# A change to a kernel

A Trainium2 kernel in raw Bass. Each change is traced through the code before it is run; then its result is given, and at the end why.

## The inputs

From the reference program:

~~~python
kernel_name = 'mk_audio_tower_d1_tok_audfeat512_r4_6cce78'
~~~

The reference program's inputs, by name, type and shape:

~~~text
x: float32 [64, 750, 128]
L0_tok_W: float32 [128, 2048]
L0_tok_b: float32 [128]
L0_attn_gamma: float32 [128]
L0_attn_beta: float32 [128]
L0_attn_wq1: float32 [512, 128]
L0_attn_wqd: float32 [512, 3]
L0_attn_wk1: float32 [512, 128]
L0_attn_wkd: float32 [512, 3]
L0_attn_wv1: float32 [512, 128]
L0_attn_wvd: float32 [512, 3]
L0_attn_wout: float32 [128, 512]
L0_ffn_gate_weight: float32 [16, 128]
L0_ffn_w1: float32 [16, 512, 128]
L0_ffn_w2: float32 [16, 128, 512]
~~~

## The kernel

This version passes the check below. Parts that the changes do not touch are left out, as marked.

~~~python
from contextlib import ExitStack
import concourse.bass as bass
from concourse import mybir
F32 = mybir.dt.float32
F32R = mybir.dt.float32r
BF16 = mybir.dt.bfloat16
I32 = mybir.dt.int32
U32 = mybir.dt.uint32
ALU = mybir.AluOpType
ACT = mybir.ActivationFunctionType
AXX = mybir.AxisListType.X
B, T, D = 64, 750, 128
P, S = 16, 8
NT = 93
MR = NT + 1
H, DH = 8, 64
E, F = 16, 512
EPS = 1e-5
GB = 4
# ... lines 20 to 23 left out
GT = GB * NT
QB = H * DH // 128
NBLK = 3 * QB
# ... lines 27 to 35 left out
ESTRIDE = 32
C_IOTA, C_BASE, C_TILE, C_BLK, C_REP, C_END = 0, E, 2 * E, 2 * E + 1, 2 * E + 1 + GB, 2 * E + 1 + GB + 128
def build(nc, x, w_tok, b_tok, gamma, beta, wq, wk, wv, cq, ck, cv, w_out, w_gate, w1, w2,
# ... lines 39 to 41 left out
    with ctx:
        def sb(name, shape, dt=F32):
            return ctx.enter_context(nc.sbuf_tensor(name, shape, dt))
        def sem(name):
            return ctx.enter_context(nc.semaphore(name))
# ... lines 47 to 49 left out
        taps = sb("taps", [D, NBLK, 3])
        wout = sb("wout", [128, QB, D])
        wgate = sb("wgate", [D, E])
        w1s = sb("w1s", [D, E * F])
        ident = sb("ident", [128, 128])
        bias = sb("bias", [NT, 2, GT], BF16)
        ident16 = sb("ident16", [128, 128], BF16)
# ... lines 57 to 61 left out
        tokT = sb("tokT", [D, GT])
        resid = sb("resid", [NT, B * D])
# ... lines 64 to 69 left out
        xn = sb("xn", [NT, GB, D])
        xnT = sb("xnT", [D, GT])
        qkv = [sb(f"qkv{u}", [128, NBLK, GB, NT]) for u in range(2)]
        early = qkv[1][:].rearrange("p k b n -> p (k b n)")
        bias32, tri32 = early[:NT, 0:2 * GT], early[:NT, 2 * GT:2 * GT + NT]
# ... lines 75 to 86 stand in the diff
        veps2 = sb("veps2", [NT, GB])
        rstd2 = sb("rstd2", [NT, GB])
        nmean2 = sb("nmean2", [NT, GB])
        shift2 = sb("shift2", [NT, GB])
        hn = [sb(f"hn{u}", [NT, GB, D]) for u in range(2)]
        hnT = sb("hnT", [D, GT])
# ... lines 93 to 108 left out
        rw = sb("rw", [NT, GB, ESTRIDE])
# ... lines 110 to 122 left out
        OUT_ROWS = ((0, 80), (80, NT))
        AHEAD = 3
        late = [qkv[u][:].rearrange("p k b n -> p (k b n)") for u in range(2)]
# ... lines 126 to 135 left out
        with ExitStack() as phase1:
            def split_sb(name, shape):
                return tuple(phase1.enter_context(nc.sbuf_tensor(f"{name}_{part}", shape, F32R)) for part in ("hi", "lo"))
# ... lines 139 to 141 left out
            wqkv_hi, wqkv_lo = split_sb("wqkv", [D, NBLK, 128])
            xnT_hi, xnT_lo = zip(*(split_sb(f"xnT{u}", [D, GT]) for u in range(2)))
# ... lines 144 to 149 left out
        tab = spare[0:1, 500:500 + 2 * 128].bitcast(I32)
        ntl, mine, tend, past, pastt, invc = (spare[:, 400 + k * E:400 + (k + 1) * E] for k in range(6))
        psTP = ctx.enter_context(nc.psum_tensor("psTP", [128, 4, 512], F32))
        psSO = ctx.enter_context(nc.psum_tensor("psSO", [128, 4, 512], F32))
        psTok, psP, psV = psTP[:, 0, :], [psTP[:, 1, :], psTP[:, 2, :]], psTP[:, 3, :]
# ... lines 155 to 162 stand in the diff
        psOut = [psX4[:NT, :, :] for psX4 in psMix]
        psX = [psS[:, 0, :], psS[:, 1, :], psV, psTok]
        psUp = [psO[:, 0, :], psO[:, 1, :], psP[0], psP[1]]
        x_in = [sem(f"x_in{u}") for u in range(2)]
        small_in, attn_w_in, proj_w_in, expert_w_in, zero_tile_out = (
            sem("small_in"), sem("attn_w_in"), sem("proj_w_in"), sem("expert_w_in"), sem("zero_tile_out"))
        tok_w_in = [sem(f"tok_w_in{s}") for s in range(GB)]
        late_w_in = sem("late_w_in")
# ... lines 171 to 179 stand in the diff
            sem("ln_stat"), sem("ln_mv"), sem("ln_veps"), sem("ln_nmean"), sem("ln_rstd"), sem("ln_shift"), sem("xn_ready"))
        xnT_tr, xnT_evac, xnT_hi_done, xnT_lo_done = (
# ... lines 182 to 192 stand in the diff
        hnT_tr, hnT_evac, gate_mm, logit_copy, top_done, topi_done, idxf_done = (
            sem("hnT_tr"), sem("hnT_evac"), sem("gate_mm"), sem("logit_copy"), sem("top_done"),
            sem("topi_done"), sem("idxf_done"))
        hot_done, mask_done, gap_done, egap_done, wden_done, w0_done, w1_done = (
            sem("hot_done"), sem("mask_done"), sem("gap_done"), sem("egap_done"), sem("wden_done"),
            sem("w0_done"), sem("w1_done"))
        rank_mm, pos_done, base_done, sel_done, slotf_done, slot_done, wsel_done, rw_done = (
            sem("rank_mm"), sem("pos_done"), sem("base_done"), sem("sel_done"), sem("slotf_done"), sem("slot_done"),
            sem("wsel_done"), sem("rw_done"))
        rwT_tr, rwT_evac = sem("rwT_tr"), sem("rwT_evac")
        scattered = [sem(f"scattered{u}") for u in range(2)]
        dve_step, tcol_ready, table_mm, table_ready, tail_ready, tails_out = (
            sem("dve_step"), sem("tcol_ready"), sem("table_mm"), sem("table_ready"), sem("tail_ready"), sem("tails_out"))
        early_step, early_tcol, early_mm, early_table = (
            sem("early_step"), sem("early_tcol"), sem("early_mm"), sem("early_table"))
        xs_in = [sem(f"xs_in{k}") for k in range(NR)]
        xs_early = [sem(f"xs_early{k}") for k in range(NRE)]
        xs_tr, xs_evac, up_mm, silu_done, sum_mm = (
            sem("xs_tr"), sem("xs_evac"), sem("up_mm"), sem("silu_done"), sem("sum_mm"))
        w_dve_ready, w_act_ready, tile_sum, part_tr, part_evac, mean_ready, down_mm, y_evac, y_rep, ymix_ready = (
            sem("w_dve_ready"), sem("w_act_ready"), sem("tile_sum"), sem("part_tr"), sem("part_evac"), sem("mean_ready"),
            sem("down_mm"), sem("y_evac"), sem("y_rep"), sem("ymix_ready"))
        mean_zero, mix_mm, out_add = sem("mean_zero"), sem("mix_mm"), sem("out_add")
        out_done = [sem(f"out_done{p}") for p in range(2)]
        iota = misc[:NT, C_IOTA:C_IOTA + E]
        def heads(psum, width):
            return psum[:NT, :, 0:4 * width].rearrange("p a (h c) -> p a h c", c=width)
        def wait(eng, s, value):
            if isinstance(value, int) and value <= 0:
                return
            eng.wait_ge(s, value)
        passed = sem("passed")
        def wait_apart(eng, s, value):
            wait(eng, s, value)
            if not isinstance(value, int):
                eng.sem_inc(passed, 1)
        class Stage:
            def more(self, t, s):
                return not isinstance(t, int) or t * GB + s + 1 < NPIECE
# ... lines 232 to 247 left out
        def fetch_tiles(eng, first):
            eng.wait_ge(table_ready, 1)
            for u in range(2):
                eng.wait_ge(scattered[u], 16 * B)
# ... lines 252 to 299 left out
        def store(eng, part):
            lo, hi = OUT_ROWS[part]
# ... lines 302 to 309 left out
        def _(sp):
            def load(q, u):
                sp.dma_start(x_raw[u][:, :], x[:, bass.ds(q * PIECE, PIECE)]).then_inc(x_in[u], 16)
# ... lines 313 to 327 left out
            for dst, src in ((bias32[:, :], c_bias), (tri32[:, :], c_tri), (wout[:, :, :], w_out), (wgate[:, :], w_gate)):
                sp.dma_start(dst, src).then_inc(attn_w_in, 16)
# ... lines 330 to 335 left out
            sp.wait_ge(zeros_ready, 1)
            sp.dma_start(rows[E * CAP:ROWS, :], zeros[:, :]).then_inc(zero_tile_out, 16)
            fetch_early(sp, 0, NRE)
            sp.wait_ge(proj_mm, NG * NBLK)
# ... lines 340 to 347 left out
        def _(pe):
# ... lines 349 to 352 left out
            def tok_taps(t, s, first, count):
                if first == 0:
                    pe.wait_ge(x_lo_done, t * GB + (s + 1))
                    if isinstance(t, int) and t == 0:
                        pe.wait_ge(wtok_lo_done, s + 1)
                        pe.wait_ge(pads_ready, 4)
                    if s == 0:
                        wait(pe, tok_evac, t)
                for j in range(first, first + count):
                    at = (j // 2) * GM + j % 2
                    mm = split_product(psTok[:, 0:GM], wtok_hi[:, s, j, :], wtok_lo[:, s, j, :],
                                       x_hi[s % 2][:, at:at + GM], x_lo[s % 2][:, at:at + GM],
                                       start=(s == 0 and j == 0), stop=(s == GB - 1 and j == 3))
                if first + count == 4:
                    mm.then_inc(tap_mm, 1)
            def proj(t, u, f, k):
                if k == 0:
                    wait(pe, xnT_lo_done, t - 1)
                    if isinstance(t, int) and t == 2:
                        pe.wait_ge(wqkv_lo_done, 1)
                        pe.wait_ge(proj_w_in, 16 * 6)
                if k == 1 and f.norm:
                    wait(pe, res_evac, t)
                if k == 10 and f.norm:
                    wait(pe, xnT_evac, t)
                wait(pe, conv_done, (t - 2) * NBLK + (k - 1))
                split_product(psP[(k + 1) % 2][:, 0:GT], wqkv_hi[:, k, :], wqkv_lo[:, k, :], xnT_hi[u][:, :], xnT_lo[u][:, :],
                              start=True, stop=True).then_inc(proj_mm, 1)
# ... lines 381 to 393 left out
            def turn_quad(q):
                wait(pe, xs_evac, QUAD * q)
                for c in range(QUAD):
                    i = q * QUAD + c
                    pe.wait_ge(xs_early[i % NRE], 16 * (i // NRE + 1))
                    nc.tensor.transpose(psTok[:, c * 128:(c + 1) * 128], xsE[i % NRE][:, :], ident[:, :]).then_inc(xs_tr, 1)
            def up_quad(q, first, count):
                for c in range(first, first + count):
                    i = q * QUAD + c
                    weights_ready_early(i)
                    pe.wait_ge(xs_evac, QUAD * (q + 1))
                    wait(pe, silu_done, i - 1)
                    if i < 2:
                        pe.wait_ge(conv_done, NG * NBLK)
                    for j in range(FB):
# ... lines 409 to 447 stand in the diff
                            pe.wait_ge(small_in, 16 * 5)
                        wait(pe, conv_done, (t - 2) * NBLK)
                        for b in range(GB):
                            mm = nc.tensor.transpose(psP[0][:NT, b * D:(b + 1) * D], tokT[:, b * NT:(b + 1) * NT],
                                                     ident[:, :])
                        mm.then_inc(tok_tr, 1)
                    if f.tok:
# ... lines 455 to 516 stand in the diff
                            mm = nc.tensor.matmul(psGate[:, b * E:(b + 1) * E], hnT[:, b * NT:(b + 1) * NT],
                                                  wgate[:, :], start=True, stop=True)
                        mm.then_inc(gate_mm, 1)
                        if q is not None:
# ... lines 521 to 526 stand in the diff
                            nc.tensor.matmul(psRank[:, (b + 1) * E:].rearrange("p (b e) -> p b e", e=E), ones16[:, :NT], later,
                                             start=False, stop=(b == GB - 2))
                        for b in range(GB):
                            mm = nc.tensor.matmul(psTot, ones16[:, :], mask[:, b * E:(b + 1) * E],
                                                  start=(b == 0), stop=(b == GB - 1))
                        mm.then_inc(rank_mm, 1)
                        if q is not None:
                            up_quad(q - 1, 2, 2)
                            turn_quad(q)
                    if f.tok:
                        tok_taps(t, s, 3, 1)
                    if f.proj:
# ... lines 539 to 546 stand in the diff
                        mm.then_inc(out_mm, 1)
                    if q is not None and s == 0:
                        up_quad(q, 0, QUAD)
                    if isinstance(t, int) and t == NG and s == 1:
                        pe.wait_ge(early_tcol, 1)
                        for c in range(2):
                            mm = nc.tensor.matmul(psTok[0:1, c * 128:(c + 1) * 128], tcol_e[:, c:c + 1], ident[:, :],
# ... lines 554 to 558 left out
            pe.wait_ge(rwT_evac, NG)
            for c in range(2):
                mm = nc.tensor.matmul(psV[0:1, c * 128:(c + 1) * 128], tcol[:, c:c + 1], ident[:, :],
                                      start=True, stop=True)
            mm.then_inc(table_mm, 1)
            def turn(r, k):
# ... lines 565 to 567 left out
                nc.tensor.transpose(psX[k % NX][:, 0:128], xs[k % NR][:, :], ident[:, :]).then_inc(xs_tr, 1)
# ... lines 569 to 614 left out
            nc.tensor.matmul(psV[:, 128:256], misc[:, C_REP:C_REP + 128], ysb[:, :], start=True,
# ... lines 616 to 626 left out
        def _(ac):
            for s in range(GB):
                ac.dma_start(wtok_raw[:, s, :, :], w_tok[:, s, :, :]).then_inc(tok_w_in[s], 16)
            def high(q, u):
                wait(ac, tap_mm, q - 1)
                nc.scalar.activation(x_hi[u][:, 0:PIECE], x_raw[u][:, :], ACT.Copy).then_inc(x_hi_done, 1)
            def tap2(t, u, k):
                wait(ac, proj_mm, (t - 2) * NBLK + (k + 1))
                if k == 0 and isinstance(t, int) and t == 2:
                    ac.wait_ge(taps_ready, 1)
                    ac.wait_ge(wqkv_lo_done, 1)
                nc.scalar.activation(qkv[u][:, k, :, :], psP[(k + 1) % 2][:, 0:GT].rearrange("p (b n) -> p b n", n=NT),
                                     ACT.Copy, scale=taps[:, k, 2:3]).then_inc(tap2_done, 1)
            ac.wait_ge(x_in[0], 16)
            high(0, 0)
            for s in range(GB):
                ac.wait_ge(tok_w_in[s], 16)
                nc.scalar.activation(wtok_hi[:, s, :, :], wtok_raw[:, s, :, :], ACT.Copy).then_inc(wtok_hi_done, 1)
            def normalise(g, rstd, shift, dst, s_shift, s_done):
                wait_apart(ac, s_shift, g + 1)
                for b in range(GB):
# ... lines 648 to 653 stand in the diff
                nc.scalar.activation(xsQ[q % 2][:, :], psTok[:, :], ACT.Copy).then_inc(xs_evac, QUAD)
            def silu_quad(q, first, count):
                for c in range(first, first + count):
                    i = q * QUAD + c
# ... lines 658 to 660 left out
                    if copies_early(i + NX) if i + NX < EARLY else copies(i + NX):
                        expert(ac, lambda d, w: nc.scalar.activation(d, w, ACT.Copy), i + NX, i + NX, w_act_ready)
            def step(t, u, f):
                for s in range(GB):
# ... lines 665 to 695 stand in the diff
                        nc.scalar.activation(xnT[:, :], psP[1][:, 0:GT], ACT.Identity, bias=bet[:, 0:1],
# ... lines 697 to 705 stand in the diff
                        wait(ac, scattered[u], (t - u - 4) * (16 * GB))
                        normalise(t - 4, rstd2, shift2, hn[u], ln2_shift, hn_ready)
# ... lines 708 to 722 stand in the diff
                    if isinstance(t, int) and t == NG + 2 and s == 3:
                        ac.wait_ge(early_table, 1)
                        ac.wait_ge(expert_w_in, 16 * 2 * GB)
                        ac.wait_ge(v_tr, (NG - 1) * GB)
                        ac.wait_ge(s_mm, (NG - 1) * GB)
                        for k in range(NX):
                            if copies_early(k):
                                expert(ac, lambda d, w: nc.scalar.activation(d, w, ACT.Copy), k, k, w_act_ready)
                    if f.gate and s == 3:
                        wait(ac, gap_done, t - 3)
                        nc.scalar.activation(egap[:, :], gap[:, :], ACT.Exp).then_inc(egap_done, 1)
                    if q == 2:
                        silu_quad(q - 1, 0, QUAD)
                        quad_copy(q)
                    if f.proj:
                        tap2(t, u, 3 * s + 2)
                    if isinstance(t, int) and t == 1 and s == 1:
                        ac.wait_ge(proj_w_in, 16 * 6)
                        nc.scalar.activation(wqkv_hi[:, :, :], wqkv_raw[:, :, :], ACT.Copy).then_inc(wqkv_hi_done, 1)
                    if isinstance(t, int) and t == 0 and s == GB - 1:
                        ac.wait_ge(small_in, 16 * 5)
                    if f.tok and s == GB - 1:
                        wait(ac, tap_mm, t * GB + GB)
                        wait(ac, tok_tr, t)
                        nc.scalar.activation(tokT[:, :].rearrange("p (b n) -> p b n", n=NT),
                                             psTok[:, 0:GM].rearrange("p (b n) -> p b n", n=MR)[:, :, 0:NT], ACT.Identity,
                                             bias=btok[:, 0:1]).then_inc(tok_evac, 1)
# ... lines 750 to 755 left out
            def xs_copy(i, k):
                ac.wait_ge(xs_tr, i + 1)
                wait(ac, up_mm, i - (NX - 1))
                nc.scalar.activation(xsT[k][:, :], psX[k][:, 0:128], ACT.Copy).then_inc(xs_evac, 1)
            def tile(r, k):
# ... lines 761 to 764 left out
                if exists(i + NX) and copies(k + NX):
                    expert(ac, lambda d, w: nc.scalar.activation(d, w, ACT.Copy), i + NX, k + NX, w_act_ready)
            for q in LAST_QUADS:
                if q == LAST_QUADS[0]:
                    quad_copy(q)
# ... lines 770 to 772 left out
                if q + 1 in LAST_QUADS:
                    quad_copy(q + 1)
# ... lines 775 to 777 left out
            silu_quad(LAST_QUADS[-1], 2, 1)
            xs_copy(EARLY + 2, 2)
            silu_quad(LAST_QUADS[-1], 3, 1)
            run_tiles(ac, tile)
# ... lines 782 to 789 stand in the diff
            for buf in x_hi + x_lo:
                nc.vector.tensor_copy(buf[:, PIECE:PIECE + 2], zeros[:, 0:2]).then_inc(pads_ready, 1)
            for s in range(GB):
                dve.wait_ge(wtok_hi_done, s + 1)
                nc.vector.tensor_tensor(wtok_lo[:, s, :, :], wtok_raw[:, s, :, :], wtok_hi[:, s, :, :].bitcast(F32),
                                        ALU.subtract).then_inc(wtok_lo_done, 1)
            dve.wait_ge(small_in, 16 * 5)
            nc.vector.tensor_copy(base[0][:, :], misc[:, C_BASE:C_BASE + E]).then_inc(consts_ready, 1)
            dve.wait_ge(rwzero_ready, 1)
            dve.wait_ge(consts_ready, 1)
            def conv(t, u, k):
                src = psP[(k + 1) % 2][:, 0:GT].rearrange("p (b n) -> p b n", n=NT)
                dst = qkv[u][:, k, :, :]
                wait(dve, tap2_done, (t - 2) * NBLK + (k + 1))
                nc.vector.scalar_tensor_tensor(dst[:, :, 1:NT], src[:, :, 0:NT - 1], taps[:, k, 1:2], dst[:, :, 1:NT],
                                               ALU.mult, ALU.add).then_inc(tap1_done, 1)
                wait(dve, tap1_done, (t - 2) * NBLK + (k + 1))
                nc.vector.scalar_tensor_tensor(dst[:, :, 2:NT], src[:, :, 0:NT - 2], taps[:, k, 0:1], dst[:, :, 2:NT],
                                               ALU.mult, ALU.add).then_inc(conv_done, 1)
# ... lines 809 to 821 left out
            def early_piece(s):
                tile_no = misc[:, C_TILE:C_TILE + 1]
                if s == 0:
                    dve.wait_ge(base_done, FULL_AFTER)
# ... lines 826 to 836 left out
                if s == 2:
# ... lines 838 to 842 left out
                    nc.vector.tensor_scalar(tcol_e[:, 1:2], tcol_e[:, 3:4], float(F), None, ALU.mult).then_inc(early_tcol, 1)
                if s == 3:
                    early_link(nc.vector.tensor_scalar(tcol_e[:, 5:6], tile_no, float(EARLY), None, ALU.is_lt))
                    early_link(nc.vector.tensor_tensor(tcol_e[:, 5:6], tcol_e[:, 5:6], tcol_e[:, 3:4], ALU.mult))
                    early_link(nc.vector.tensor_tensor(used_e[:, :], tend_e[:, :], fl_e[:, :], ALU.subtract))
                    early_link(nc.vector.tensor_scalar(used_e[:, :], used_e[:, :], float(EARLY), None, ALU.min))
                    early_link(nc.vector.tensor_scalar(tend_e[:, :], tend_e[:, :], float(EARLY), None, ALU.min))
                    early_link(nc.vector.tensor_tensor(used_e[:, :], tend_e[:, :], used_e[:, :], ALU.subtract))
            def tile_total(i, src):
                wait_apart(dve, silu_done, i + 1)
                nc.vector.tensor_reduce(part[:, bass.ds(i, 1), :].rearrange("p i j -> p (i j)"),
                                        src[:, :].rearrange("p (j n) -> p j n", n=128), AXX, ALU.add)\
                    .then_inc(tile_sum, 1)
            def first_weights():
                dve.wait_ge(expert_w_in, 16 * 2 * GB)
                dve.wait_ge(v_tr, (NG - 1) * GB)
# ... lines 859 to 867 left out
            def step(t, u, f):
                for s in range(GB):
                    n = (t - 3) * GB + s
                    prev = f.attn and s > 0 or f.last and s == 0
                    q = quad(t, s)
                    if f.scat and s == 0:
                        place(t - 5, 1 - u)
                    if f.gate and s == 1:
                        wait(dve, res_add, (t - 3) * GB)
                        stats(t - 4, stat2, mv2, ln2_stat, ln2_mv)
                        if not f.attn:
                            sum_quad(0)
                    if f.gate and s == 3:
                        choose(t - 4)
                    if f.norm and s == 2:
                        wait(dve, res_evac, t)
# ... lines 884 to 915 stand in the diff
                        conv(t, u, 3 * s + 1)
                    if f.proj:
                        conv(t, u, 3 * s + 2)
                    if isinstance(t, int) and t == NG + 2 and s == 3:
                        first_weights()
                    if prev:
                        dve.wait_ge(out_mm, n)
                        res = resid[:, bass.ds((n - 1) * D, D)]
                        nc.vector.tensor_tensor(res, psWout, res, ALU.add).then_inc(res_add, 1)
                    if f.gate and s == 2:
                        route(t - 4)
                    if isinstance(t, int) and t == NG + 3 and s == 0:
                        nc.vector.memset(mean[:, :, :], 0.0).then_inc(mean_zero, 1)
                    if isinstance(t, int) and t == NG - 1:
                        early_piece(s)
                    if isinstance(t, int) and t == NG and s == 2:
                        dve.wait_ge(early_mm, 1)
                        nc.vector.tensor_copy(tab_e[:, :], psTok[0:1, 0:2 * 128]).then_inc(early_table, 1)
            def route(g):
                wait(dve, gate_mm, g + 1)
                nc.vector.tensor_copy(logit[:, :, :].rearrange("p b e -> p (b e)"), psGate).then_inc(logit_copy, 1)
                wait_apart(dve, logit_copy, g + 1)
# ... lines 938 to 944 left out
                nc.vector.tensor_tensor(gap[:, :], top[:, :, 1], top[:, :, 0], ALU.subtract).then_inc(gap_done, 1)
            def choose(g):
# ... lines 947 to 949 left out
                nc.vector.tensor_tensor(hot[:, :, :], iota.unsqueeze(1).broadcast_to([NT, 2 * GB, E]),
                                        idxf[:, :, :].rearrange("p k b -> p (k b)").unsqueeze(2)
                                        .broadcast_to([NT, 2 * GB, E]), ALU.is_equal).then_inc(hot_done, 1)
# ... lines 953 to 955 left out
            def rank(g, u):
                wait(dve, rank_mm, g + 1)
                was = base[u]
                nc.vector.tensor_tensor(pos[:, :].rearrange("p (b e) -> p b e", e=E),
                                        psRank.rearrange("p (b e) -> p b e", e=E),
                                        was[:NT, :].unsqueeze(1).broadcast_to([NT, GB, E]), ALU.add)\
                    .then_inc(pos_done, 1)
                nc.vector.tensor_tensor(base[1 - u][:, :], was[:, :], psTot, ALU.add).then_inc(base_done, 1)
            def place(g, u):
# ... lines 965 to 967 left out
                nc.vector.reciprocal(wts[:, 0, :], wden[:, :]).then_inc(w0_done, 1)
                wait(dve, pos_done, g + 1)
# ... lines 970 to 974 left out
                nc.vector.tensor_tensor(wts[:, 1, :], egap[:, :], wts[:, 0, :], ALU.mult).then_inc(w1_done, 1)
                wait(dve, sel_done, g + 1)
                nc.vector.tensor_reduce(slotf[:, :], sel[:, :, :], AXX, ALU.add).then_inc(slotf_done, 1)
                wait(dve, w1_done, g + 1)
                nc.vector.tensor_tensor(wsel[:, :, :], hot[:, :, :],
                                        wts[:, :, :].rearrange("p k b -> p (k b)").unsqueeze(2)
                                        .broadcast_to([NT, 2 * GB, E]), ALU.mult).then_inc(wsel_done, 1)
# ... lines 982 to 984 left out
                wait(dve, rwT_evac, g)
                nc.vector.tensor_tensor(rw[:, :, 0:E], wsel[:, 0:GB, :], wsel[:, GB:, :], ALU.add).then_inc(rw_done, 1)
                wait(dve, base_done, g + 1)
# ... lines 988 to 1022 left out
            nc.vector.tensor_copy(tab[:, :], psV[0:1, 0:2 * 128]).then_inc(table_ready, 1)
# ... lines 1024 to 1042 left out
            nc.vector.tensor_copy(ymix[:, :], psV[:, 128:256]).then_inc(ymix_ready, 1)
# ... lines 1044 to 1049 left out
        def _(pool):
# ... lines 1051 to 1054 left out
            def constants():
                pool.wait_ge(small_in, 16 * 5)
                pool.wait_ge(attn_w_in, 16 * 4)
                nc.gpsimd.tensor_copy(bias[:, :, :].rearrange("p a n -> p (a n)"), bias32[:, :]).then_inc(bias_cast, 1)
                nc.gpsimd.tensor_copy(ident16[:, :], ident[:, :]).then_inc(bias_cast, 1)
                nc.gpsimd.tensor_copy(tri[:, :], tri32[:, :]).then_inc(bias_cast, 1)
                nc.gpsimd.memset(ones16[:, :], 1.0).then_inc(bias_cast, 1)
# ... lines 1062 to 1064 left out
            def step(t, u, f):
                for s in range(GB):
# ... lines 1067 to 1070 left out
                    if f.norm and s == 2:
# ... lines 1072 to 1080 left out
                        nc.gpsimd.tensor_tensor(shift[:, :], nmean[:, :], rstd[:, :], ALU.mult).then_inc(ln_shift, 1)
                    if f.gate and s == 1:
# ... lines 1083 to 1091 left out
                        nc.gpsimd.tensor_tensor(shift2[:, :], nmean2[:, :], rstd2[:, :], ALU.mult).then_inc(ln2_shift, 1)
                    if f.tok and f.more(t, s):
                        low(t * GB + (s + 1), (s + 1) % 2)
                    if isinstance(t, int) and t == 2 and s == 0:
                        constants()
                    if isinstance(t, int) and 4 <= t <= 5:
# ... lines 1098 to 1100 left out
                    if f.norm and s == 3:
                        wait(pool, xnT_hi_done, t)
                        nc.gpsimd.tensor_tensor(xnT_lo[1 - u][:, :], xnT[:, :], xnT_hi[1 - u][:, :].bitcast(F32), ALU.subtract)\
                            .then_inc(xnT_lo_done, 1)
                    if f.scat and f.attn:
                        scatter(t - 5, u, 2 * s, 2)
                    if f.scat and f.gate and not f.attn and s == 1:
# ... lines 1108 to 1118 left out
def kernel(**inputs):
    import numpy as np
    import concourse.bacc as bacc
    from concourse.bass_utils import run_bass_kernel_spmd
    x = np.asarray(inputs["x"])
    padded = np.zeros((B, MR * S, D), x.dtype)
    padded[:, :T] = x
    def w(name):
        return np.asarray(inputs[name])
    def blocks(a):
        return a.T.reshape(D, QB, 128)
# ... lines 1130 to 1136 stand in the diff
    misc[:, C_TILE] = np.arange(128)
    misc[:, C_BLK:C_BLK + GB] = np.arange(128)[:, None] // ESTRIDE == np.arange(GB)
    misc[:, C_REP:C_REP + 128] = np.arange(128)[None, :] % ESTRIDE == np.arange(128)[:, None] % ESTRIDE
    data = {
        "x": padded.reshape(NG, GB, MR, S, D).transpose(4, 0, 3, 1, 2).reshape(D, B * S * MR),
# ... lines 1142 to 1147 left out
        "w_out": w("L0_attn_wout").T.reshape(QB, 128, D).transpose(1, 0, 2),
# ... lines 1149 to 1151 left out
        "c_ident": np.eye(128, dtype=np.float32),
        "c_bias": alibi.reshape(NT, 2 * GT).astype(np.float32),
        "c_tri": (i < j).astype(np.float32),
# ... lines 1155 to 1158 left out
    for name, a in data.items():
        a = np.ascontiguousarray(a)
        arrays[f"in_{name}"] = a
        args.append(nc.dram_tensor(f"in_{name}", a.shape, mybir.dt.from_np(a.dtype), kind="ExternalInput").ap())
    args.append(nc.dram_tensor("out_0", (B, NT, D), F32, kind="ExternalOutput").ap())
# ... lines 1164 to 1166 left out
~~~

## The check

Each version is built for the chip and then run in the instruction-level simulator with its race detector on. The run must end, and the outputs must be finite and agree with the reference within bounds. A version can fail by a data race, a semaphore race, a deadlock, NaN or inf, wrong values, a read of memory that it has not written, or a refusal by the build. The simulator fills memory that was never written with NaN and refuses most reads of bytes that still belong to an earlier tile.

## Change 1, to the kernel above

~~~diff
--- before.py
+++ after.py
@@ -75,12 +75,11 @@
         early0 = qkv[0][:].rearrange("p k b n -> p (k b n)")
         wtok_raw = early0[:, 0:P * D].rearrange("p (s j e) -> p s j e", s=GB, j=4)
         wqkv_raw = early0[:, P * D:P * D + NBLK * 128].rearrange("p (k c) -> p k c", c=128)
-        vrow = [sb(f"vrow{u}", [NT, H, DH + 1]) for u in range(2)]
-        rmax = sb("rmax", [NT, 2, 4])
-        shifted = sb("shifted", [NT, 2, 4, NT])
+        vrow = [sb(f"vrow{u}", [NT, H, DH]) for u in range(2)]
+        rmin = sb("rmin", [NT, 2, 4])
+        prob = sb("prob", [NT, 2, 4, NT])
         probT = sb("probT", [NT, 2, 4, NT])
         rden = sb("rden", [NT, 2, 4])
-        attn = sb("attn", [NT, H * DH])
         attnT = sb("attnT", [128, QB, NT])
         stat2 = sb("stat2", [NT, GB, 6])
         mv2 = sb("mv2", [NT, GB, 2])
@@ -155,8 +154,9 @@
         psS, psO = psSO[:, 0:2, :], psSO[:, 2:4, :]
         psMix = [psTP, psSO]
         psWout = psO[:NT, 0, 384:512]
-        psTot = psO[:, 0, 264:264 + E]
+        psTot = psO[:, 1, 0:E]
         psRT = psV[:, 384:384 + NT]
+        psPT = [psO[:NT, 0, 0:GT], psV[:NT, 0:GT]]
         psHn = psO[:, 1, 0:GT]
         psGate = psO[:NT, 1, 384:448]
         psRank = psO[:NT, 1, 448:512]
@@ -171,9 +171,8 @@
         wtok_hi_done, wtok_lo_done, wqkv_hi_done, wqkv_lo_done, pads_ready = (
             sem("wtok_hi_done"), sem("wtok_lo_done"), sem("wqkv_hi_done"), sem("wqkv_lo_done"), sem("pads_ready"))
         half_ready = sem("half_ready")
-        consts_ready, zeros_ready, taps_ready, bias_cast, vones_ready, rwzero_ready = (
-            sem("consts_ready"), sem("zeros_ready"), sem("taps_ready"), sem("bias_cast"),
-            sem("vones_ready"), sem("rwzero_ready"))
+        consts_ready, zeros_ready, taps_ready, bias_cast, rwzero_ready = (
+            sem("consts_ready"), sem("zeros_ready"), sem("taps_ready"), sem("bias_cast"), sem("rwzero_ready"))
         x_hi_done, x_lo_done = sem("x_hi_done"), sem("x_lo_done")
         tap_mm, tok_evac, tok_tr, res_evac = sem("tap_mm"), sem("tok_evac"), sem("tok_tr"), sem("res_evac")
         ln_stat, ln_mv, ln_veps, ln_nmean, ln_rstd, ln_shift, xn_ready = (
@@ -182,11 +181,11 @@
             sem("xnT_tr"), sem("xnT_evac"), sem("xnT_hi_done"), sem("xnT_lo_done"))
         proj_mm, tap2_done, tap1_done, conv_done = (
             sem("proj_mm"), sem("tap2_done"), sem("tap1_done"), sem("conv_done"))
-        v_tr, v_evac, s_mm, max_done, shift_done = (
-            sem("v_tr"), sem("v_evac"), sem("s_mm"), sem("max_done"), sem("shift_done"))
-        p_tr, p_evac, pv_mm, den_done, norm_done = (
-            sem("p_tr"), sem("p_evac"), sem("pv_mm"), sem("den_done"), sem("norm_done"))
-        a_tr, a_evac, out_mm, res_add = sem("a_tr"), sem("a_evac"), sem("out_mm"), sem("res_add")
+        v_tr, v_evac, s_mm, min_done, exp_done = (
+            sem("v_tr"), sem("v_evac"), sem("s_mm"), sem("min_done"), sem("exp_done"))
+        rden_done, prob_ready, p_tr, p_evac, pv_mm = (
+            sem("rden_done"), sem("prob_ready"), sem("p_tr"), sem("p_evac"), sem("pv_mm"))
+        a_evac, out_mm, res_add = sem("a_evac"), sem("out_mm"), sem("res_add")
         ln2_stat, ln2_mv, ln2_veps, ln2_nmean, ln2_rstd, ln2_shift, hn_ready = (
             sem("ln2_stat"), sem("ln2_mv"), sem("ln2_veps"), sem("ln2_nmean"), sem("ln2_rstd"), sem("ln2_shift"),
             sem("hn_ready"))
@@ -409,39 +408,71 @@
                         mm = nc.tensor.matmul(psP[i % 2][:, j * 128:(j + 1) * 128], wtile[i % NX][:, j * 128:(j + 1) * 128],
                                               xsQ[q % 2][:, c * 128:(c + 1) * 128], start=True, stop=True)
                     mm.then_inc(up_mm, 1)
+            def scores(t, u, s, n):
+                if s == 0:
+                    wait(pe, conv_done, (t - 3) * NBLK + 2 * QB)
+                    if isinstance(t, int) and t == 3:
+                        pe.wait_ge(bias_cast, 4)
+                        pe.wait_ge(attn_w_in, 16 * 4)
+                wait(pe, exp_done, n * 2)
+                wait(pe, rden_done, n)
+                for a in range(2):
+                    nc.tensor.matmul(psS[:NT, a, 0:4 * NT], ident16[:NT, :NT], bias[:, a, :],
+                                     start=True, stop=False, skip_group_check=True)
+                for hh in range(4):
+                    for a in range(2):
+                        lo = 64 * a
+                        mm = nc.tensor.matmul(psS[:NT, a, hh * NT:(hh + 1) * NT],
+                                              qkv[1 - u][lo:lo + 64, hh, s, :], qkv[1 - u][lo:lo + 64, QB + hh, s, :],
+                                              start=False, stop=True, skip_group_check=True)
+                mm.then_inc(s_mm, 1)
+            def turn_prob(t, f, s, n):
+                pe.wait_ge(prob_ready, n)
+                wait(pe, res_add, n - 1)
+                pe.wait_ge(v_evac, n)
+                if f.scat and s == 1:
+                    wait(pe, rwT_evac, t - 4)
+                for a in range(2):
+                    for hh in range(4):
+                        mm = nc.tensor.transpose(psPT[a][:, hh * NT:(hh + 1) * NT], prob[:, a, hh, :], ident[:NT, :NT])
+                    mm.then_inc(p_tr, 1)
+            def turn_values(t, u, f, s, n):
+                if s == 0:
+                    pe.wait_ge(conv_done, (t - 2) * NBLK)
+                wait(pe, p_evac, n * 2)
+                for j in range(QB):
+                    mm = nc.tensor.transpose(psV[:NT, j * 128:(j + 1) * 128],
+                                             qkv[1 - u][:, 2 * QB + j, s, :], ident[:, :])
+                mm.then_inc(v_tr, 1)
+            def weigh(s, n):
+                pe.wait_ge(p_evac, n * 2)
+                pe.wait_ge(v_evac, n)
+                for hh in range(4):
+                    for a in range(2):
+                        mm = nc.tensor.matmul(psO[64 * a:64 * a + 64, 0, hh * NT:(hh + 1) * NT],
+                                              vrow[(s + 1) % 2][:, 2 * hh + a, :], probT[:, a, hh, :],
+                                              start=True, stop=True)
+                mm.then_inc(pv_mm, 1)
             def step(t, u, f):
                 for s in range(GB):
                     n = (t - 3) * GB + s
                     prev = f.attn and s > 0 or f.last and s == 0
                     q = quad(t, s)
+                    if f.attn:
+                        scores(t, u, s, n)
+                    if f.proj:
+                        proj(t, u, f, 3 * s)
                     if prev:
-                        pe.wait_ge(shift_done, n)
-                        for a in range(2):
-                            for hh in range(4):
-                                mm = nc.tensor.transpose(psS[:NT, a, hh * NT:(hh + 1) * NT], shifted[:, a, hh, :],
-                                                         ident[:NT, :NT])
-                            mm.then_inc(p_tr, 1)
+                        turn_prob(t, f, s, n)
                     if f.gate and s == 2:
                         wait(pe, hn_ready, t - 3)
-                        wait(pe, norm_done, n - 1 if f.attn else B)
+                        wait(pe, base_done, t - 4)
                         for b in range(GB):
                             mm = nc.tensor.transpose(psHn[:, b * NT:(b + 1) * NT], hn[u][:, b, :],
                                                      ident[:NT, :NT])
                         mm.then_inc(hnT_tr, 1)
                     if q is not None and s == 2:
                         turn_quad(q)
-                    if f.proj and s == 0:
-                        proj(t, u, f, 3 * s)
-                    if f.attn:
-                        if s == 0:
-                            pe.wait_ge(conv_done, (t - 2) * NBLK)
-                        wait(pe, a_evac, n - 1)
-                        for j in range(QB):
-                            mm = nc.tensor.transpose(psV[:NT, j * 128:(j + 1) * 128],
-                                                     qkv[1 - u][:, 2 * QB + j, s, :], ident[:, :])
-                        mm.then_inc(v_tr, 1)
-                    if f.proj and s > 0:
-                        proj(t, u, f, 3 * s)
                     if f.norm and s == 0:
                         wait(pe, tok_evac, t)
                         if isinstance(t, int) and t == 1:
@@ -455,62 +486,27 @@
                         tok_taps(t, s, 0, 1)
                     if q is not None and s == 0:
                         turn_quad(q)
-                    if prev:
-                        pe.wait_ge(p_evac, n * 2)
-                        pe.wait_ge(v_evac, n)
-                        wait(pe, norm_done, n - 1)
-                        wait(pe, res_add, n - 1)
-                        if f.gate and s == 2:
-                            wait(pe, hnT_evac, t - 3)
-                        if f.gate and s == 3:
-                            wait(pe, logit_copy, t - 3)
-                        if f.scat and s == 0:
-                            wait(pe, pos_done, t - 4)
-                        for h in range(H):
-                            mm = nc.tensor.matmul(psO[:NT, h // 4, (h % 4) * (DH + 1):(h % 4 + 1) * (DH + 1)],
-                                                  probT[:, h % 2, h // 2, :], vrow[(s + 1) % 2][:, h, :],
-                                                  start=True, stop=True)
-                        mm.then_inc(pv_mm, 1)
+                    if f.attn:
+                        turn_values(t, u, f, s, n)
                     if f.norm and s == 3:
                         wait(pe, xn_ready, t)
                         wait(pe, conv_done, (t - 2) * NBLK + 9)
                         for b in range(GB):
                             mm = nc.tensor.transpose(psP[1][:, b * NT:(b + 1) * NT], xn[:, b, :], ident[:NT, :NT])
                         mm.then_inc(xnT_tr, 1)
-                    if f.attn:
-                        if s == 0 and isinstance(t, int) and t == 3:
-                            pe.wait_ge(bias_cast, 4)
-                            pe.wait_ge(attn_w_in, 16 * 4)
-                        wait(pe, p_evac, n * 2)
-                        for a in range(2):
-                            nc.tensor.matmul(psS[:NT, a, 0:4 * NT], ident16[:NT, :NT], bias[:, a, :],
-                                             start=True, stop=False, skip_group_check=True)
-                        for hh in range(4):
-                            for a in range(2):
-                                lo = 64 * a
-                                mm = nc.tensor.matmul(psS[:NT, a, hh * NT:(hh + 1) * NT],
-                                                      qkv[1 - u][lo:lo + 64, hh, s, :], qkv[1 - u][lo:lo + 64, QB + hh, s, :],
-                                                      start=False, stop=True, skip_group_check=True)
-                        mm.then_inc(s_mm, 1)
+                    if f.tok:
+                        tok_taps(t, s, 1, 1)
+                    if prev:
+                        weigh(s, n)
                     if f.proj:
                         proj(t, u, f, 3 * s + 1)
                     if f.tok:
-                        tok_taps(t, s, 1, 2)
-                    if f.attn and prev:
-                        pe.wait_ge(v_evac, n + 1)
+                        tok_taps(t, s, 2, 1)
                     if f.scat and s == 0:
                         wait(pe, rw_done, t - 4)
-                        wait(pe, a_evac, n - 1 if prev else B)
-                        mm = nc.tensor.transpose(psRT, rw[:, :, :].rearrange("p b e -> p (b e)"),
-                                                 ident[:NT, :NT])
-                        if not prev:
-                            mm.then_inc(rwT_tr, 1)
-                    if prev:
-                        pe.wait_ge(norm_done, n)
-                        for j in range(QB):
-                            mm = nc.tensor.transpose(psV[:, j * NT:(j + 1) * NT], attn[:, j * 128:(j + 1) * 128],
-                                                     ident[:NT, :NT])
-                        mm.then_inc(a_tr, 1)
+                        wait(pe, v_evac, n + 1 if f.attn else B)
+                        nc.tensor.transpose(psRT, rw[:, :, :].rearrange("p b e -> p (b e)"),
+                                            ident[:NT, :NT]).then_inc(rwT_tr, 1)
                     if f.gate and s == 2:
                         wait(pe, hnT_evac, t - 3)
                         for b in range(GB):
@@ -521,6 +517,7 @@
                             up_quad(q, 0, 2)
                     if f.gate and s == 3:
                         wait(pe, mask_done, t - 3)
+                        wait(pe, pos_done, t - 4)
                         nc.tensor.matmul(psRank[:, :], tri[:, :], mask[:, :], start=True, stop=False)
                         for b in range(GB - 1):
                             later = mask[:, b * E:(b + 1) * E].unsqueeze(1).broadcast_to([NT, GB - 1 - b, E])
@@ -539,8 +536,6 @@
                         proj(t, u, f, 3 * s + 2)
                     if prev:
                         pe.wait_ge(a_evac, n)
-                        if f.gate and s == 3:
-                            wait(pe, base_done, t - 3)
                         for j in range(QB):
                             mm = nc.tensor.matmul(psWout, attnT[:, j, :], wout[:, j, :],
                                                   start=(j == 0), stop=(j == QB - 1))
@@ -648,6 +643,12 @@
                     i = nc.scalar.activation(dst[:, b, :], resid[:, bass.ds(g * (GB * D) + b * D, D)], ACT.Identity,
                                              bias=shift[:, b:b + 1], scale=rstd[:, b:b + 1])
                 i.then_inc(s_done, 1)
+            def exponentials(a):
+                for hh in range(4):
+                    i = nc.scalar.activation(prob[:, a, hh, :], psS[:NT, a, hh * NT:(hh + 1) * NT], ACT.Exp,
+                                             bias=rmin[:, a, hh:hh + 1], scale=-1.0,
+                                             accum_out=psS[:NT, a, 4 * NT + hh:4 * NT + hh + 1])
+                i.then_inc(exp_done, 1)
             def quad_copy(q):
                 ac.wait_ge(xs_tr, QUAD * (q + 1))
                 wait(ac, up_mm, QUAD * (q - 1))
@@ -665,31 +666,34 @@
                     n = (t - 3) * GB + s
                     prev = f.attn and s > 0 or f.last and s == 0
                     q = quad(t, s)
-                    if prev:
-                        wait(ac, pv_mm, n - 1)
-                        for a in range(2):
-                            ac.wait_ge(p_tr, n * 2 - 1 + a)
-                            nc.scalar.activation(probT[:, a, :, :].rearrange("p h n -> p (h n)"),
-                                                 psS[:NT, a, 0:4 * NT], ACT.Exp).then_inc(p_evac, 1)
-                    if f.gate and s == 2:
-                        wait(ac, hnT_tr, t - 3)
-                        nc.scalar.activation(hnT[:, :], psHn, ACT.Copy).then_inc(hnT_evac, 1)
-                    if f.attn:
-                        ac.wait_ge(v_tr, n + 1)
-                        wait(ac, pv_mm, n - 1)
-                        if isinstance(t, int) and t == 3 and s == 0:
-                            ac.wait_ge(vones_ready, 2)
-                        nc.scalar.activation(vrow[s % 2][:, :, 0:DH],
-                                             psV[:NT, :].rearrange("p (h d) -> p h d", d=DH), ACT.Copy)\
-                            .then_inc(v_evac, 1)
-                    if q == 0 or q == 1:
-                        quad_copy(q)
                     if f.proj:
                         tap2(t, u, 3 * s)
                     if f.norm and s == 0:
                         wait(ac, tok_tr, t)
                         nc.scalar.activation(resid[:, bass.ds((t - 1) * (GB * D), GB * D)], psP[0][:NT, :],
                                              ACT.Copy).then_inc(res_evac, 1)
+                    if f.tok and f.more(t, s):
+                        ac.wait_ge(x_in[(s + 1) % 2], t * (16 * GB // 2) + (16 * ((s + 1) // 2) + 16))
+                        high(t * GB + (s + 1), (s + 1) % 2)
+                    if prev:
+                        wait(ac, pv_mm, n - 1)
+                        for a in range(2):
+                            ac.wait_ge(p_tr, n * 2 - 1 + a)
+                            nc.scalar.activation(probT[:, a, :, :].rearrange("p h n -> p (h n)"), psPT[a],
+                                                 ACT.Copy).then_inc(p_evac, 1)
+                    if f.gate and s == 2:
+                        wait(ac, hnT_tr, t - 3)
+                        nc.scalar.activation(hnT[:, :], psHn, ACT.Copy).then_inc(hnT_evac, 1)
+                    if f.attn:
+                        ac.wait_ge(min_done, n + 1)
+                        wait(ac, p_tr, n * 2)
+                        exponentials(0)
+                        ac.wait_ge(v_tr, n + 1)
+                        wait(ac, pv_mm, n - 1)
+                        nc.scalar.activation(vrow[s % 2][:, :, :].rearrange("p h d -> p (h d)"), psV[:NT, :], ACT.Copy)\
+                            .then_inc(v_evac, 1)
+                    if q == 0 or q == 1:
+                        quad_copy(q)
                     if f.norm and s == 3:
                         wait(ac, xnT_tr, t)
                         wait(ac, xnT_lo_done, t - 1)
@@ -697,9 +701,8 @@
                                              scale=gam[:, 0:1]).then_inc(xnT_evac, 1)
                         wait(ac, xnT_evac, t)
                         nc.scalar.activation(xnT_hi[1 - u][:, :], xnT[:, :], ACT.Copy).then_inc(xnT_hi_done, 1)
-                    if f.tok and f.more(t, s):
-                        ac.wait_ge(x_in[(s + 1) % 2], t * (16 * GB // 2) + (16 * ((s + 1) // 2) + 16))
-                        high(t * GB + (s + 1), (s + 1) % 2)
+                    if f.attn:
+                        exponentials(1)
                     if f.norm and s == 2:
                         normalise(t - 1, rstd, shift, xn, ln_shift, xn_ready)
                     if f.gate and s == 1:
@@ -708,15 +711,12 @@
                     if f.proj:
                         tap2(t, u, 3 * s + 1)
                     if f.scat and s == 0:
-                        if prev:
-                            ac.wait_ge(a_tr, n)
-                        else:
-                            ac.wait_ge(rwT_tr, 1)
+                        wait(ac, rwT_tr, t - 4)
                         nc.scalar.activation(rwT[:, bass.ds((t - 5) * NT, NT)], psRT, ACT.Copy).then_inc(rwT_evac, 1)
                     if prev:
-                        ac.wait_ge(a_tr, n)
+                        ac.wait_ge(pv_mm, n)
                         wait(ac, out_mm, n - 1)
-                        nc.scalar.activation(attnT[:, :, :].rearrange("p j n -> p (j n)"), psV[:, 0:GT],
+                        nc.scalar.activation(attnT[:, :, :].rearrange("p j n -> p (j n)"), psO[:, 0, 0:GT],
                                              ACT.Copy).then_inc(a_evac, 1)
                     if q == 0:
                         silu_quad(q, 0, QUAD)
@@ -782,8 +782,6 @@
             store(ac, 1)
         @block.vector
         def _(dve):
-            for u in range(2):
-                nc.vector.memset(vrow[u][:, :, DH:DH + 1], 1.0).then_inc(vones_ready, 1)
             nc.vector.memset(zeros[:, :], 0.0).then_inc(zeros_ready, 1)
             nc.vector.memset(rw[:, :, :], 0.0).then_inc(rwzero_ready, 1)
             dve.wait_ge(zeros_ready, 1)
@@ -884,32 +882,24 @@
                         stats(t - 1, stat, mv, ln_stat, ln_mv)
                     if isinstance(t, int) and t == 1 and s == 2:
                         dve.wait_ge(proj_w_in, 16 * 6)
-                        nc.vector.tensor_scalar(taps[:, 0:QB, :], taps[:, 0:QB, :], float(DH) ** -0.5, None,
+                        nc.vector.tensor_scalar(taps[:, 0:QB, :], taps[:, 0:QB, :], -float(DH) ** -0.5, None,
                                                 ALU.mult).then_inc(taps_ready, 1)
                         dve.wait_ge(wqkv_hi_done, 1)
                         nc.vector.tensor_tensor(wqkv_lo[:, :, :], wqkv_raw[:, :, :], wqkv_hi[:, :, :].bitcast(F32),
                                                 ALU.subtract).then_inc(wqkv_lo_done, 1)
                         dve.wait_ge(taps_ready, 1)
+                    if f.attn:
+                        dve.wait_ge(s_mm, n + 1)
+                        nc.vector.tensor_reduce(rmin[:, :, :], heads(psS, NT), AXX, ALU.min).then_inc(min_done, 1)
                     if f.proj:
                         conv(t, u, 3 * s)
-                    if prev:
-                        o = heads(psO, DH + 1)
-                        dve.wait_ge(pv_mm, n)
-                        nc.vector.reciprocal(rden[:, :, :], o[:, :, :, DH]).then_inc(den_done, 1)
-                        dve.wait_ge(den_done, n)
-                        wait(dve, a_tr, n - 1)
-                        nc.vector.tensor_tensor(attn[:, :].rearrange("p (a h d) -> p a h d", a=2, d=DH),
-                                                o[:, :, :, 0:DH],
-                                                rden[:, :, :].unsqueeze(3).broadcast_to([NT, 2, 4, DH]),
-                                                ALU.mult).then_inc(norm_done, 1)
                     if f.attn:
-                        dve.wait_ge(s_mm, n + 1)
-                        nc.vector.tensor_reduce(rmax[:, :, :], heads(psS, NT), AXX, ALU.max).then_inc(max_done, 1)
-                        dve.wait_ge(max_done, n + 1)
-                        wait(dve, p_tr, n * 2)
-                        nc.vector.tensor_tensor(shifted[:, :, :, :], heads(psS, NT),
-                                                rmax[:, :, :].unsqueeze(3).broadcast_to([NT, 2, 4, NT]),
-                                                ALU.subtract).then_inc(shift_done, 1)
+                        dve.wait_ge(exp_done, n * 2 + 2)
+                        nc.vector.reciprocal(rden[:, :, :], psS[:NT, :, 4 * NT:4 * NT + 4]).then_inc(rden_done, 1)
+                        dve.wait_ge(rden_done, n + 1)
+                        nc.vector.tensor_tensor(prob[:, :, :, :], prob[:, :, :, :],
+                                                rden[:, :, :].unsqueeze(3).broadcast_to([NT, 2, 4, NT]),
+                                                ALU.mult).then_inc(prob_ready, 1)
                     if f.gate and s == 3:
                         rank(t - 4, u)
                     if f.proj:
@@ -1130,7 +1120,7 @@
     def tapcols(a):
         return a.reshape(QB, 128, 3).transpose(1, 0, 2)
     i, j = np.arange(NT)[:, None], np.arange(NT)[None, :]
-    alibi = np.stack([np.where(j <= i, (j - i) * 0.5 ** (h + 1), -1e30) for a in range(2) for h in range(a, H, 2)], 1)
+    alibi = np.stack([np.where(j <= i, (i - j) * 0.5 ** (h + 1), 1e30) for a in range(2) for h in range(a, H, 2)], 1)
     misc = np.zeros((128, C_END), np.float32)
     misc[:, C_IOTA:C_IOTA + E] = np.arange(E)
     misc[:, C_BASE:C_BASE + E] = np.arange(E) * CAP
~~~

### Trace

1. Hunks in order.
 - SBUF: `vrow` loses its ones column, `rmax` becomes `rmin`, `shifted` becomes `prob`, and `attn` goes.
 - PSUM: `psTot` moves from psO bank 0 to `psO[:, 1, 0:E]`; `psPT` is new, at psO bank 0 and psV.
 - Semaphores: `vones_ready`, `max_done`, `shift_done`, `den_done`, `norm_done` and `a_tr` go; `min_done`, `exp_done`, `rden_done` and `prob_ready` come.
 - PE: `scores`, `turn_prob`, `turn_values`, `weigh`, with a new order in `step`, rwT and rank waits.
 - ACT: `exponentials` with `accum_out` into psS; `probT` by Copy; `attnT` from psO bank 0.
 - DVE: min, reciprocal and multiply replace the normalisation; taps get a negative scale.
 - Host: the alibi sign flips.

2. Arithmetic. GT = 4*93 = 372. With taps negated for blocks 0..QB-1, scores become −q·k/8, and the bias is (i−j)·slope or +1e30. psS therefore holds −S. `rmin` = −max S. Exp(−1·psS + rmin) = exp(S − max S). The masked term is exp(−1e30) = 0. The sign is right, and the bias operand `rmin[:, a, hh:hh+1]` is a [93,1] SBUF pointer.

3. Accumulator columns. `accum_out=psS[:NT, a, 372+hh]` reaches columns 372..375 of 512. It is fp32 in PSUM, which ScalarE may write. Does the accumulator read conflict with earlier contents? The ScalarE notes say it adds the results of the instruction along the free dimension. The reciprocal reads `psS[:NT, :, 372:376]`, [93,2,4], after `exp_done >= 2n+2`, so all eight are written. Whether the eight ACTs complete in order: ScalarE is strict FIFO, and the last instruction of each group increments.

4. psS bank ordering. PE scores n waits `exp_done >= 2n` and `rden_done >= n`; both cover last reads of psS for n−1. The min reads after `s_mm >= n+1`. `exponentials(0)` waits `min_done >= n+1`, so DVE has left both banks. DVE reciprocal waits on both exponentials. `exponentials(1)` touches bank 1 while nothing else does.

5. `prob` reuse. ACT writes prob[a=0] for n after `wait(ac, p_tr, n*2)`. Transposes for n−1 add 2 each, so p_tr = 2n means iteration n−1's prob is consumed. DVE multiply n−1 precedes through `prob_ready >= n`. In the final drain step (f.last, s=0) prev holds without attn, with n = 256: p_tr reaches 512. `rmin` reuse: DVE min n writes rmin while the exponentials n−1 might read; DVE had waited `exp_done >= 2n` in n−1. `rden` is read by DVE multiply n−1 and rewritten by reciprocal n: scores n waits only rden_done, but `exponentials(0)` waits p_tr 2n, which comes after prob_ready n, and DVE waits exp_done. Closed.

6. psPT[0], psO bank 0 columns 0..371. Who reads bank 0? ACT attnT copy reads columns 0..371 after `pv_mm >= n`; DVE adds psWout (columns 384..511). `turn_prob` n waits `res_add >= n−1`. out_mm n−1 had waited a_evac n−1, so the attnT read of n−1 is complete. psWout is written by `start=(j==0)` in bank 0 after a_evac; the bits cleared do not matter, for the other data is finished. `weigh` writes psO bank 0 at 64a partitions after `p_evac >= 2n`, so ACT has read psPT[0]. At n=1 the res_add wait is skipped, rightly.

7. `weigh` shape: out = vrow[:, h, :].T @ probT: K=93, M=64, N=93, output partitions 64a..64a+63, bank 0. h = 2hh+a, probT[:, a, hh, :] is [key, query]. Heads with h%2 = a sit at partition 64a of block hh, which matches `attnT[:, j, :]` with rows of block j. vrow[:, 2hh+a, :] comes from psV[:, j*128+...], head 2j+a at offset 64a. Consistent. Both column groups write one bank at different partitions, and both are row tile 0. `start=True` clears per quadrant; each group is single, so no loss.

8. psPT[1] in psV, columns 0..371 of the psV bank. Who last used it? turn_values n−1 wrote psV and ACT read it: `v_evac >= n` means n evacuations done. psRT at psV 384..476: at s==1 the wait is `rwT_evac >= t−4`; scat at t, s=0 writes for the (t−5)th, so its evac is number t−4. ACT's rwT copy is read concurrently with PE only if PE writes psV before s==1; next psV writer after psRT in s=0 is turn_prob at s=1. In the tail without attn, the psV writes are none in turn_prob except f.last s=0, before psRT. rw transpose waits `v_evac` at `n + 1 if f.attn else B`. For f.last s=0, prev: turn_prob writes psPT[1], ACT evacuates it; `v_evac >= B`=256 says nothing of that, but `weigh` on PE already waited `p_evac >= 2n`. Good.

9. turn_values n waits `p_evac >= 2n` before overwriting psV. ACT produces p_evac 2n before blocking: ACT at slot s does tap2(3s), res_evac, high, then waits `p_tr` 2n−1, 2n; PE turn_prob needs prob_ready n, from DVE slot s−1, res_add n−1 (DVE slot s−1, later in that slot), v_evac n. No cycle. ACT then waits min_done n+1: DVE needs s_mm n+1, issued at the head of the PE slot, after exp_done 2n and rden_done n. DVE min of slot s comes after DVE slot s−1's `prev` wait on `out_mm >= n−1`, which PE issues in slot s−1. Fine.

10. vrow reuse: ACT writes vrow[s%2] after `pv_mm >= n−1`; the user of that buffer is n−2, whose weigh is pv_mm number n−1. Closed. probT likewise after pv_mm n−1. attnT copy: `out_mm >= n−1`.

11. psO bank 1: psHn 0..371, psGate 384..447, psRank 448..511, psTot now 0..15. No attention output uses bank 1 any more. psTot overlaps psHn: psHn write waits `base_done >= t−4`, so the prior psTot read is over. psTot write at s==3 comes after hnT_evac (waited at s==2). Bank exclusion: gate_mm writes at s==2 after hnT_evac; psRank writes at s==3 wait mask_done t−3, which follows logit_copy through route. DVE rank reads psRank and psTot; next PE write to bank 1 is the following group's psHn, waiting base_done t−4, where base_done comes after pos_done in DVE's order. rank at t is call g=t−4, giving base_done t−3; at t+1 the wait is t−3. Closed. psRank `start=True` clears bits of psTot's quadrants, then psTot's own start re-clears after psRank has ended. psTot groups accumulate over b uninterrupted.

12. Does `start=True` on psTot lose rank data? Bits only are cleared, and psRank is complete.

13. Early-tile users: `up_quad` writes psP, `psUp` uses psO banks 0/1 late; first waits are in unprinted lines. `psX` uses psS, psV. The late tiles' PE ordering formerly leaned perhaps on `norm_done` or `a_tr`; unprinted lines naming removed semaphores would fail, and the diff shows every changed line, so none is evident. `heads` still serves psS. xs_copy/turn on psS banks: DVE's last reciprocal precedes prob_ready 256, waited by PE.

14. Deadlock at the psP tap chain. PE slot order: scores, proj(3s), turn_prob, res transpose, tok_taps(0), turn_values, xn transpose, tap 1, weigh, proj(3s+1). At s=3 xn transpose waits conv_done (t−2)·12+9 → needs block 8, done in slot 2, and xn_ready from ACT slot 2. ACT slot 3 waits v_tr n+1 before xnT_tr; PE emits turn_values before it. DVE slot s: min, conv(3s), then exp_done 2n+2, which needs ACT's `exponentials(1)`; at s=3 ACT first awaits xnT_tr and xnT_lo_done t−1. tok_taps(t,s,0) waits x_lo_done from Pool for piece 4t+s, fed by ACT `high` of the previous slot, which waits `tap_mm >= q−1`. ACT `high(4t+s+1)` in slot s now waits `tap_mm >= 4t+s`, which is piece 4t+s−1's end (slot s−1). Fine. ACT now does high before probT; at s=0, res_evac waits tok_tr, issued by PE after turn_prob, and turn_prob waits v_evac n (slot before) and prob_ready n. So no cycle: p_tr precedes tok_tr.

15. res_evac at s=0 against proj: the tok transposes write psP[0], waiting conv_done (t−2)·12, whereas proj(k=0) wrote psP[1]. proj k=1 waits res_evac t. DVE stats at s=2 wait res_evac. Gate s==2: psHn waits hn_ready t−3, from ACT slot 1, which comes after `exponentials(1)`; needs ln2_shift from Pool and DVE stats slot 1, before DVE's min. Closed.

16. Precision and operand rules: transposes of fp32 prob with fp32 ident; one PSUM input in DVE instructions; the reciprocal's only input is psS; the multiply has both inputs in SBUF at partition 0. `qkv` reuse: conv for t+1 overwrites qkv[1−u] via tap2; V blocks of slot 3 are read by turn_values before v_tr, and ACT has waited v_tr n+1 in order; scores slot 3 precede it on the PE. Closed.

17. Forecast: no step found a fault. The riskiest new access is the psO bank 0 sharing among transposed probabilities, outputs and psWout, closed by `wait(pe, res_add, n - 1)` and `pe.wait_ge(p_evac, n * 2)`. Residual doubt rests on the accumulator landing in psS beside its own input. A pass is expected.

Verdict before the run: it passes the check (chance of passing: 71 in 100).

### Result

The version passed the check. It also gave the right result on a Trainium2 chip.

## Why change 1 passed

A near version failed with a data race:

~~~text
PsumBankConflict: PSUM bank conflict (core 0): PE WRITE(psSO) and the earlier DVE READ(psSO) both use PSUM bank 4, partitions 0-31, and nothing orders them: the earlier instruction is DVE instruction #57 and engine PE is only synchronized with DVE instructions through #56.
Prior Instruction I-8031 : DVE Reciprocal wait:S[exp_done]>=2 out=[dt.float32@rden_set:[[8, 93], [1, 8]]] in=[dt.float32@psSO_set+372:[[2048, 93], [512, 2], [1, 4]]]  update:S[rden_done]++1
[cut]
~~~

From that version to this one:

~~~diff
--- before.py
+++ after.py
@@ -416,4 +416,5 @@
                         pe.wait_ge(attn_w_in, 16 * 4)
                 wait(pe, exp_done, n * 2)
+                wait(pe, rden_done, n)
                 for a in range(2):
                     nc.tensor.matmul(psS[:NT, a, 0:4 * NT], ident16[:NT, :NT], bias[:, a, :],
@@ -426,8 +427,10 @@
                                               start=False, stop=True, skip_group_check=True)
                 mm.then_inc(s_mm, 1)
-            def turn_prob(n):
+            def turn_prob(t, f, s, n):
                 pe.wait_ge(prob_ready, n)
-                wait(pe, a_evac, n - 1)
+                wait(pe, res_add, n - 1)
                 pe.wait_ge(v_evac, n)
+                if f.scat and s == 1:
+                    wait(pe, rwT_evac, t - 4)
                 for a in range(2):
                     for hh in range(4):
@@ -438,6 +441,4 @@
                     pe.wait_ge(conv_done, (t - 2) * NBLK)
                 wait(pe, p_evac, n * 2)
-                if f.scat and s == 1:
-                    wait(pe, rwT_evac, t - 4)
                 for j in range(QB):
                     mm = nc.tensor.transpose(psV[:NT, j * 128:(j + 1) * 128],
@@ -463,5 +464,5 @@
                         proj(t, u, f, 3 * s)
                     if prev:
-                        turn_prob(n)
+                        turn_prob(t, f, s, n)
                     if f.gate and s == 2:
                         wait(pe, hn_ready, t - 3)
@@ -536,5 +537,4 @@
                     if prev:
                         pe.wait_ge(a_evac, n)
-                        wait(pe, res_add, n - 1)
                         for j in range(QB):
                             mm = nc.tensor.matmul(psWout, attnT[:, j, :], wout[:, j, :],
~~~

The easiest place to break is the score bank at the turn of an item. DVE's `reciprocal` reads the exponent sums at `psS[:NT, :, 4 * NT:4 * NT + 4]`, in the same two banks that `scores` overwrites for the next item.

`wait(pe, exp_done, n * 2)` shows that ACT has finished, not that DVE's `reciprocal` has. The reciprocal of item n − 1 starts on that same count, `exp_done >= 2n`, so that wait leaves it free to run beside PE. `wait(pe, rden_done, n)` adds the missing edge, because the reciprocal increments `rden_done` when it completes.

The near version lacked that line. Its message names a Reciprocal with `wait:S[exp_done]>=2` reading `psSO_set+372`, which is item 0. PE was synchronized with DVE only through #56, one short of #57. The PE write is not printed by name; likely it is the bias matmul of `scores` for n = 1, whose old wait was also `exp_done >= 2`.

The columns may be disjoint (0 to 371 against 372 to 375), yet the bank is shared. The Trainium skill's PSUM page says two engines on one bank and quadrant collide whatever the columns, so the ordering must be by bank. The message and the page agree.

The trace in hindsight. The forecast was right. Step 4 decided it: it pairs `exp_done >= 2n` with `rden_done >= n` as covering the last reads of psS.

Three steps carry a wrong count. Step 5 says "with n = 256: p_tr reaches 512"; B = 64, so the last n is 64 and `p_tr` reaches 128. Step 8 says "`v_evac >= B`=256"; it is 64. Step 13 says "prob_ready 256"; it is 64. None of the orderings depends on these.

Step 13 rests on left-out lines for the late tiles. The doubt in step 17, the accumulator landing in psS beside its own input, is settled for this kernel by the simulator pass and by the right result on the chip.

To carry over. When a change puts a small side result in spare columns of a PSUM bank that matmuls refill, check that the next matmul waits for the reader of that side result as well as for the engine that wrote it, since collisions go by bank and quadrant.
